# A change to a kernel

A Trainium2 kernel in Tile for eight cores. Each change is traced through the code before it is run; then its result is given, and at the end why.

## The inputs

From the reference program:

~~~python
kernel_name = 'mk_adj_resnorm_d1_adj_r2_1f7e69'
_drawn_inputs = setup_float32
def setup_float32(seed: int=0):
    np.random.seed(seed)
    _w = jnp.asarray
    def _rec_inputs():
        import jax
        import jax.numpy as jnp
        _gk = jax.random.key(0)
        x = -0.0001071 + 1.001 * jax.random.normal(jax.random.fold_in(_gk, 1), (8, 1500, 64), jnp.float32)
        _w = (1.0 + jnp.arange(1500, dtype=jnp.float32)) ** (-0.5)
        _w = _w / _w.mean()
        _pij = jnp.clip(0.0106667 * _w[:, None] * _w[None, :], 0.0, 1.0)
        _a = jax.random.uniform(jax.random.fold_in(_gk, 2), (8, 1500, 1500)) < _pij
        _af = _a.astype(jnp.float32)
        adj = _af
        return (x, adj)
    x, adj = _rec_inputs()
    def _L0_gnn_setup():
        import jax, jax.numpy as jnp
        import numpy as np
        B, N, F = (2, 1500, 64)
        H, OUT, ATT = (4, 16, 16)
        DENSITY = 0.01
        key = jax.random.key(0)
        ks = jax.random.split(key, 6)
        h = jax.random.normal(ks[0], (B, N, F), dtype=jnp.float32)
        a = (jax.random.uniform(ks[1], (B, N, N)) < DENSITY).astype(jnp.float32)
        glorot = lambda k, shape: jax.random.uniform(k, shape, jnp.float32, -1.0, 1.0) * jnp.sqrt(6.0 / (shape[-2] + shape[-1]))
        kernel = glorot(ks[2], (H, F, OUT))
        attention_kernel = glorot(ks[3], (H, F, ATT))
        attention_kernel_2 = glorot(ks[4], (H, F, ATT))
        bias = jax.random.normal(ks[5], (1, 1, H, OUT), dtype=jnp.float32) * 0.01
        return {'h': h, 'a': a, 'kernel': kernel, 'attention_kernel': attention_kernel, 'attention_kernel_2': attention_kernel_2, 'bias': bias}
    _L0_gnn_all = _L0_gnn_setup()
    _L0_gnn_in = {k: v for k, v in _L0_gnn_all.items() if k in ('kernel', 'attention_kernel', 'attention_kernel_2', 'bias')}
    del _L0_gnn_all
    return {'x': x, 'adj': adj, 'L0_gnn_kernel': _L0_gnn_in['kernel'], 'L0_gnn_attention_kernel': _L0_gnn_in['attention_kernel'], 'L0_gnn_attention_kernel_2': _L0_gnn_in['attention_kernel_2'], 'L0_gnn_bias': _L0_gnn_in['bias']}
def setup_float32(seed=0):
    import zlib
    import numpy as np
    out = dict(_drawn_inputs(seed))
    spreads = {}
    factors = {'L0_gnn_bias': 7.56}
    for name, (base, spread) in spreads.items():
        noise = np.random.default_rng([zlib.crc32(name.encode()), seed]).standard_normal(out[name].shape)
        drawn = base * np.exp(spread * noise) if base else spread * noise
        out[name] = jnp.asarray(drawn.astype(out[name].dtype))
    for name, factor in factors.items():
        out[name] = (out[name] * factor).astype(out[name].dtype)
    return out
def setup_inputs():
    return {k: jnp.asarray(v).astype(jnp.bfloat16) for k, v in setup_float32(0).items()}
~~~

## The kernel

This version passes the check below.

~~~python
import concourse.bass as bass
import concourse.tile as tile
from concourse import mybir
F32 = mybir.dt.float32
BF16 = mybir.dt.bfloat16
ACTF = mybir.ActivationFunctionType
OP = mybir.AluOpType
AX = mybir.AxisListType
ET = mybir.EngineType
N = 1500
NT = 12
CH = [(0, 512), (512, 512), (1024, 476)]
MS = [min(128 * t, N - 128) for t in range(NT)]
PSC = 2.0 ** -11
ESC = 0.2 / PSC
def input_shard_spec():
    b = ("core_a", "core_b", "hbm")
    return {"x": (b, None, None), "adj": (b, None, None)}
def _units():
    pats = {
        0: [2, 2, "ft0", 2, 2, "fo1", 2, 2, "ft1", 2, 2, "fo2", 2, 2, "ft2", 2, 2, 2, "fs1", 2, 2, 2, "fs2",
            2, 2, 2, 1, 2, 2, 2, 1, 2],
        1: [2, 2, 1, 2, 2, 2, 1, 2, 2, 2, "T0", 2, 2, 2, 1, 2, 2, 2, 1, 2, 2, 2, 1, 2, 2, 2, 1, 2],
        2: [2, 2, 1, 2, 2, 2, 1, 2, 2, 2, "T1", 2, 2, 2, 1, 2, 2, 2, 1, 2, 2, 2, 1, 2, 2, 2, 1, 2],
    }
    units = []
    for c in range(3):
        heads = [(t, h) for t in range(NT) for h in (0, 2, 1, 3)]
        for it in pats[c]:
            if isinstance(it, int):
                take, heads = heads[:it], heads[it:]
                if take:
                    units.append(("H", c, take))
            elif it[0] == "T":
                units.append(("T", int(it[1])))
            else:
                units.append(("P", it[:2], int(it[2])))
        while heads:
            take, heads = heads[:2], heads[2:]
            units.append(("H", c, take))
    return units
def kernel(tc, ins, outs):
    nc = tc.nc
    x, adj = ins["x"], ins["adj"]
    kern, k1, k2, bias = (ins["L0_gnn_kernel"], ins["L0_gnn_attention_kernel"],
                          ins["L0_gnn_attention_kernel_2"], ins["L0_gnn_bias"])
    out = outs[0]
    with (
        tc.sbuf_pool(name="const", bufs=1) as cp,
        tc.sbuf_pool(name="work", bufs=3) as wp,
        tc.sbuf_pool(name="fin", bufs=2) as fp,
        tc.psum_pool(name="z2", bufs=3) as z2p,
        tc.psum_pool(name="z1", bufs=1) as z1p,
        tc.psum_pool(name="ap", bufs=1) as ap_,
        tc.manual_schedule(engines={ET.PE, ET.Activation, ET.DVE}),
    ):
        xn = cp.tile([128, 3, 4, 64], BF16, name="xn")
        ws = cp.tile([65, 4, 32], BF16, name="ws")
        wo = cp.tile([65, 4, 32], BF16, name="wo")
        wf = cp.tile([65, 4, 32], BF16, name="wf")
        nc.vector.memset(ws[:], 0.0)
        nc.vector.memset(wo[:], 0.0)
        nc.vector.memset(wf[:], 0.0)
        nc.sync.dma_start(out=xn[:, 0:2].rearrange("p c j f -> p c (j f)"),
                          in_=x[0, 0:1024, :].rearrange("(c p j) f -> p c (j f)", c=2, j=4))
        nc.sync.dma_start(out=wo[0:64, :, 0:16], in_=k2[:, :, :].rearrange("h f d -> f h d"))
        nc.sync.dma_start(out=ws[0:64, :, 0:16], in_=k1[:, :, :].rearrange("h f d -> f h d"))
        nc.sync.dma_start(out=xn[0:119, 2], in_=x[0, 1024:1500, :].rearrange("(p j) f -> p j f", j=4))
        nc.gpsimd.dma_start(out=wf[0:64, :, 0:16], in_=kern[:, :, :].rearrange("h f d -> f h d"))
        nc.gpsimd.dma_start(out=wf[64:65, :, 0:16], in_=bias[0, :, :, :])
        at = cp.tile([128, NT, 1504], BF16, name="at")
        atx = cp.tile([128, NT, 16], BF16, name="atx")
        first = [(0, 1), (1, 4), (4, 8), (8, 11)]
        rest = [(0, 4), (4, 8), (8, 11)]
        for ci, (n0, n1) in enumerate(((0, 512), (512, 1024), (1024, 1488))):
            for b0, b1 in (first if ci == 0 else rest):
                nc.sync.dma_start_transpose(out=at[:, b0:b1, n0:n1], in_=adj[0, n0:n1, 128 * b0:128 * b1])
            nc.sync.dma_start_transpose(out=at[:, 11:12, n0:n1], in_=adj[0, n0:n1, N - 128:N])
        nc.sync.dma_start_transpose(out=atx[:, 0:11, :], in_=adj[0, N - 16:N, 0:1408])
        nc.sync.dma_start_transpose(out=atx[:, 11:12, :], in_=adj[0, N - 16:N, N - 128:N])
        warm = cp.tile([128, 512], BF16, name="warm")
        nc.vector.memset(warm[:], 0.0)
        idb = cp.tile([128, 128], BF16, name="idb")
        nc.gpsimd.memset(idb[:], 0.0)
        nc.gpsimd.affine_select(out=idb[:], in_=idb[:], compare_op=OP.not_equal, fill=1.0, base=0,
                                pattern=[[-1, 128]], channel_multiplier=1)
        cc4 = cp.tile([128, 4], F32, name="cc4")
        nc.gpsimd.memset(cc4[:], 0.0)
        nc.gpsimd.affine_select(out=cc4[:], in_=cc4[:], compare_op=OP.not_equal, fill=-1.0625, base=-16,
                                pattern=[[-32, 4]], channel_multiplier=1)
        nc.gpsimd.tensor_copy(at[:, :, 1488:1500], atx[:, :, 4:16])
        ccol = cp.tile([128, 1], F32, name="ccol")
        nc.vector.reduce_sum(ccol[:], cc4[:], axis=AX.X)
        mask = [cp.tile([128, 1], F32, name=f"mask{i}") for i in range(2)]
        for i in range(2):
            for q in range(4):
                nc.vector.memset(mask[i][32 * q:32 * q + 32], 1.0 if q % 2 == i else 0.0)
        eshift = cp.tile([128, 1], F32, name="eshift")
        nc.vector.memset(eshift[:], ESC)
        epsc = cp.tile([128, 1], F32, name="epsc")
        nc.vector.memset(epsc[:], 1e-5)
        mhalf = cp.tile([128, 4], F32, name="mhalf")
        nc.vector.memset(mhalf[:], -0.5)
        nc.vector.memset(wo[64:65, :, 16:17], 1.0)
        nc.vector.memset(wf[64:65, :, 16:17], 1.0)
        xT = [cp.tile([65, 512], BF16, name=f"xT{c}") for c in range(3)]
        for c in range(3):
            nc.vector.memset(xT[c][64:65, :], 1.0)
        tb = cp.tile([65, 128], BF16, name="tb")
        fs1 = [cp.tile([128, 512], BF16, name=f"fs1{c}") for c in range(3)]
        fs2 = [cp.tile([128, 512], BF16, name=f"fs2{c}") for c in range(3)]
        fo = [[cp.tile([128, 512], BF16, name=f"fo{i}{c}") for c in range(3)] for i in range(2)]
        ft = [cp.tile([128, 4, 4, 32], BF16, name=f"ft{c}") for c in range(3)]
        res = [cp.tile([128, 4, 64], BF16, name=f"res{c}") for c in range(3)]
        nc.gpsimd.memset(res[2][:], 0.0)
        tl = cp.tile([128, 1], F32, name="tl")
        nc.scalar.activation(tl[:], epsc[:], ACTF.Exp, scale=-1.0)
        def flat(wt_):
            return wt_[:].rearrange("f h d -> f (h d)")
        wz = z2p.tile([128, 2, 512], F32, name="wz", tag="z2")
        def fill(n):
            for i in range(n):
                nc.tensor.matmul(wz[:, i % 2, :], lhsT=warm[:, 0:128], rhs=warm[:], start=True, stop=True)
        fill(6)
        pta = z1p.tile([64, 2, 128], BF16, name="pta", tag="z1")
        ptb = z2p.tile([64, 2, 128], BF16, name="ptb", tag="z2")
        pt12 = ap_.tile([64, 2, 4, 128], BF16, name="pt12", tag="agg")
        def trx(c, pt, js):
            w4 = CH[c][1] // 4
            for i, j in enumerate(js):
                nc.tensor.transpose(pt[:, i, 0:w4], xn[0:w4, c, j, :], idb[0:w4, 0:w4])
        def evx(eng, c, pt, js):
            w4 = CH[c][1] // 4
            o = xT[c][0:64, 0:4 * w4].rearrange("f (p j) -> f j p", j=4)[:, js[0]:js[-1] + 1]
            eng(o, pt[:, 0:len(js), 0:w4])
        def proj(dst, w_, c):
            w = CH[c][1]
            nc.tensor.matmul(dst[:, 0:w], lhsT=flat(w_), rhs=xT[c][:, 0:w], start=True, stop=True)
        def mkfs2(c):
            w = CH[c][1]
            nc.gpsimd.tensor_scalar(fs2[c][:, 0:w], fs1[c][:, 0:w], 0.25, ccol[:], OP.mult, OP.add)
        trx(0, pta, (0, 1))
        trx(0, ptb, (2, 3))
        trx(1, pt12[:, 0], range(4))
        evx(nc.vector.tensor_copy, 0, pta, (0, 1))
        evx(nc.scalar.copy, 0, ptb, (2, 3))
        pp0 = z2p.tile([128, 512], F32, name="pp0", tag="z2")
        pp1 = z1p.tile([128, 512], F32, name="pp1", tag="z1")
        proj(pp0, ws, 0)
        proj(pp1, wo, 0)
        trx(2, pt12[:, 1], range(4))
        nc.scalar.mul(fs1[0][:], pp0[:], PSC)
        nc.vector.tensor_scalar_mul(fo[0][0][:, 0:128], pp1[:, 0:128], mask[0][:])
        nc.vector.tensor_scalar_mul(fo[1][0][:, 0:128], pp1[:, 0:128], mask[1][:])
        mkfs2(0)
        def late0():
            nc.scalar.activation(fo[0][0][:, 128:512], pp1[:, 128:512], ACTF.Copy, scale=mask[0][:])
            nc.scalar.activation(fo[1][0][:, 128:512], pp1[:, 128:512], ACTF.Copy, scale=mask[1][:])
            evx(nc.scalar.copy, 1, pt12[:, 0], range(4))
            nc.vector.tensor_scalar_mul(tb[64:65, :], wf[64:65].rearrange("f h d -> f (h d)"), 1e-30)
        units = _units()
        U = len(units)
        s1 = [k for k, u in enumerate(units) if u[0] == "H" and len(u[2]) == 1]
        onact = set(s1[:-1])
        st = [dict() for _ in units]
        agg = [None] * 3
        asb = [None] * 3
        pending = []
        def mslice(t):
            if t < 11:
                return t // 4, 128 * (t % 4)
            return 2, MS[11] - 1024
        def emit_S(k):
            u = units[k]
            if u[0] == "H":
                _, c, hs = u
                w = CH[c][1]
                z = (z2p if len(hs) == 2 else z1p).tile([128, len(hs), 512], F32, name="z", tag=f"z{len(hs)}")
                st[k]["z"] = z
                for i, (t, h) in list(enumerate(hs)) * (3 if 1 < k < 14 else 2 if 1 < k < 28 else 1):
                    fc, o = mslice(t)
                    nc.tensor.matmul(z[:, i, 0:w], lhsT=fo[h % 2][fc][64 * (h // 2):64 * (h // 2) + 64, o:o + 128],
                                     rhs=fs1[c][64 * (h // 2):64 * (h // 2) + 64, 0:w], start=True, stop=True)
            elif u[0] == "P":
                z = z1p.tile([128, 512], F32, name="pz", tag="z1")
                st[k]["z"] = z
                if u[1] == "ft":
                    g = u[2]
                    for q in range(4):
                        fc, o = mslice(4 * g + q)
                        nc.tensor.matmul(z[:, 128 * q:128 * q + 128], lhsT=xT[fc][:, o:o + 128], rhs=flat(wf),
                                         start=True, stop=True)
                else:
                    proj(z, wo if u[1] == "fo" else ws, u[2])
            else:
                c = u[1]
                T = z1p.tile([128, 4, 4, 32], BF16, name="T", tag="z1")
                st[k]["z"] = T
                transT(c, T)
        def amask(k):
            _, c, hs = units[k]
            n0, w = CH[c]
            t0, t1 = hs[0][0], hs[-1][0]
            a = at[:, t0:t1 + 1, n0:n0 + w]
            if len(hs) == 2 and t0 == t1:
                a = a.broadcast_to((128, 2, w))
            return a
        def emit_relu(k):
            _, c, hs = units[k]
            w = CH[c][1]
            z = st[k]["z"]
            if k in onact:
                nc.scalar.activation(z[:, :, 0:w], z[:, :, 0:w], ACTF.Relu)
            else:
                nc.vector.scalar_tensor_tensor(z[:, :, 0:w], z[:, :, 0:w], 0.0, amask(k), OP.max, OP.add)
        def emit_S2(k):
            _, c, hs = units[k]
            w = CH[c][1]
            z = st[k]["z"]
            for i, (t, h) in enumerate(hs):
                fc, o = mslice(t)
                nc.tensor.matmul(z[:, i, 0:w], lhsT=fo[h % 2][fc][64 * (h // 2):64 * (h // 2) + 64, o:o + 128],
                                 rhs=fs2[c][64 * (h // 2):64 * (h // 2) + 64, 0:w], start=False, stop=True, skip_group_check=True)
        def emit_exp(k):
            _, c, hs = units[k]
            w = CH[c][1]
            z = st[k]["z"]
            L = len(hs)
            wt = wp.tile([128, L, 512], BF16, name="wt", tag=f"wt{L}", bufs=12 if L == 2 else 5)
            if k in onact:
                w0 = wp.tile([128, L, 512], BF16, name="w0", tag="w0", bufs=2)
                nc.scalar.activation(w0[:, :, 0:w], z[:, :, 0:w], ACTF.Exp, scale=ESC, bias=eshift[:])
                nc.gpsimd.tensor_tensor(wt[:, :, 0:w], w0[:, :, 0:w], amask(k), OP.mult)
            else:
                nc.scalar.activation(wt[:, :, 0:w], z[:, :, 0:w], ACTF.Exp, scale=ESC)
            st[k]["wt"] = wt
            for i, (t, h) in enumerate(hs):
                pending.append((k, c, t, h, wt[:, i, 0:w]))
        def emit_G(item):
            k, c, t, h, wv = item
            w = CH[c][1]
            if agg[c] is None:
                agg[c] = ap_.tile([128, 512], F32, name="agg", tag="agg")
                nc.tensor.matmul(agg[c][:, 0:w], lhsT=tb[64:65, :], rhs=xT[c][64:65, 0:w], start=True, stop=False,
                                 skip_group_check=True)
            if t == 11:
                lhsT = ft[2][:, 3, h, :]
            else:
                lhsT = ft[t // 4][:, t % 4, h, :]
            nc.tensor.matmul(agg[c][32 * h:32 * h + 32, 0:w], lhsT=lhsT, rhs=wv, start=False,
                             stop=(t == NT - 1), skip_group_check=True)
        def emit_asb(c):
            w = CH[c][1]
            asb[c] = fp.tile([128, 512], BF16, name="asb")
            nc.vector.tensor_copy(asb[c][:, 0:w], agg[c][:, 0:w])
        def transT(c, T):
            n0, w = CH[c]
            for j in range(4):
                nc.tensor.transpose(T[0:w // 4, j].rearrange("p h d -> p (h d)"),
                                    asb[c][:, 0:w].rearrange("q (p j) -> q j p", j=4)[:, j, :], idb[:])
        fin = {}
        def fin_start(c, T):
            P = CH[c][1] // 4
            f = fin[c] = dict(T=T, P=P)
            f["rc"] = fp.tile([128, 16, 1], F32, name="rc")
            f["y"] = fp.tile([128, 4, 64], F32, name="y")
            f["bs"] = fp.tile([128, 4, 6], F32, name="bs")
            f["mv"] = fp.tile([128, 4, 2], F32, name="mv")
            f["rs"] = fp.tile([128, 4], F32, name="rs")
        def fin_rc(c):
            f = fin[c]
            P = f["P"]
            f["Tm"] = f["T"][0:P].rearrange("p j h d -> p (j h) d")
            nc.vector.reciprocal(f["rc"][0:P], f["Tm"][:, :, 16:17])
        def fin_y(c, eng):
            f = fin[c]
            P, y = f["P"], f["y"]
            yv = y[0:P].rearrange("p j (h d) -> p (j h) d", h=4)
            nc.vector.scalar_tensor_tensor(yv, f["Tm"][:, :, 0:16], 0.0, f["rc"][0:P].broadcast_to((P, 16, 16)),
                                           OP.max, OP.mult)
            eng.tensor_tensor(y[0:P], y[0:P], xn[0:P, c], OP.add)
        def fin_stats(c):
            f = fin[c]
            P = f["P"]
            for j in range(4):
                nc.vector.bn_stats(f["bs"][0:P, j], f["y"][0:P, j])
            for j in range(4):
                nc.vector.bn_aggr(f["mv"][0:P, j], f["bs"][0:P, j])
        def fin_out(c, eng):
            f = fin[c]
            P, y, mv, rs = f["P"], f["y"], f["mv"], f["rs"]
            if c < 2:
                nc.gpsimd.tensor_tensor(rs[0:P], mv[0:P, :, 1], epsc[0:P].broadcast_to((P, 4)), OP.add)
                nc.gpsimd.tensor_tensor(rs[0:P], rs[0:P], mhalf[0:P], OP.pow)
            else:
                nc.scalar.activation(rs[0:P], mv[0:P, :, 1], ACTF.Sqrt, bias=epsc[0:P])
            eng.tensor_tensor(y[0:P], y[0:P], mv[0:P, :, 0:1].broadcast_to((P, 4, 64)), OP.subtract)
            if c == 2:
                nc.vector.reciprocal(rs[0:P], rs[0:P])
            eng.tensor_tensor(res[c][0:P], y[0:P], rs[0:P].rearrange("p (j o) -> p j o", o=1).broadcast_to((P, 4, 64)),
                              OP.mult)
        every = [cp.tile([128, 8, 256], BF16, name=f"every{c}") for c in range(3)]
        def exchange(c):
            n0, w = CH[c]
            with tc.collective(replica_groups=[list(range(8))], shared_outs=[every[c][:]], sems=1) as cc:
                (recv,) = cc.sems
                inc = cc.remote_dma_broadcast_einops(every[c][:], res[c][:].rearrange("p j d -> p (j d)"),
                                                     remote_sem=recv, repeat="R p f -> S p R f")
                cc.wait_inc(recv, inc, acquire=[every[c][:]])
            nc.sync.dma_start(out=out[:, n0:n0 + w, :].rearrange("b (p j) d -> p b (j d)", j=4),
                              in_=every[c][0:w // 4])
        last = {c: max(k for k, u in enumerate(units) if u[0] == "H" and u[1] == c) for c in range(3)}
        flushed = -1
        stage = {}
        heldS = []
        def is_z1(k):
            return units[k][0] != "H" or len(units[k][2]) == 1
        def is_act(k):
            return 0 <= k < U and k in onact
        emit_S(0)
        emit_S(1)
        emit_S(2)
        late0()
        for k in range(U + 6):
            kind = units[k][0] if k < U else None
            if kind == "H" and k not in onact:
                emit_relu(k)
            if k in stage:
                stage[k]()
            for c in range(3):
                if flushed >= c and asb[c] is None:
                    if k >= last[c] + 4:
                        emit_asb(c)
            if kind == "H":
                if not is_act(k):
                    emit_S2(k)
                    emit_exp(k)
            elif kind == "P":
                _, what, c = units[k]
                z = st[k]["z"]
                if what == "ft":
                    nc.scalar.copy(ft[c][:].rearrange("p t h d -> p (t h d)"), z[:])
                    if c == 0:
                        evx(nc.vector.tensor_copy, 2, pt12[:, 1], range(4))
                    if c == 2:
                        nc.gpsimd.memset(ft[2][0:36, 3], 0.0)
                else:
                    w = CH[c][1]
                    if what == "fo":
                        nc.scalar.activation(fo[0][c][:, 0:w], z[:, 0:w], ACTF.Copy, scale=mask[0][:])
                        nc.scalar.activation(fo[1][c][:, 0:w], z[:, 0:w], ACTF.Copy, scale=mask[1][:])
                    else:
                        nc.scalar.mul(fs1[c][:, 0:w], z[:, 0:w], PSC)
                        mkfs2(c)
            elif kind == "T":
                c = units[k][1]
                fin_start(c, st[k]["z"])
                fin_rc(c)
                stage[k + 1] = lambda c=c: fin_y(c, nc.gpsimd)
                stage[k + 3] = lambda c=c: fin_stats(c)
                stage[k + 4] = lambda c=c: (fin_out(c, nc.gpsimd), exchange(c))
            if is_act(k + 1):
                emit_relu(k + 1)
            while heldS:
                emit_S(heldS.pop())
            if is_act(k - 1):
                emit_S2(k - 1)
                emit_exp(k - 1)
            if k == last[2]:
                nc.scalar.activation(tl[:], eshift[:], ACTF.Sqrt)
            if k + 3 < U and not is_z1(k + 3):
                if is_act(k):
                    heldS.append(k + 3)
                else:
                    emit_S(k + 3)
            if 2 < k + 2 < U and is_z1(k + 2):
                emit_S(k + 2)
            def ready(it):
                lag = 3 if it[0] in onact else 2
                c = it[1]
                return it[0] + lag <= k and (c == 0 or asb[c - 1] is not None)
            if k + 1 >= U or is_z1(k + 1) or any(last[c] + 3 <= k <= last[c] + 4 for c in range(3)):
                while pending and ready(pending[0]):
                    c = pending[0][1]
                    emit_G(pending.pop(0))
                    if not any(it[1] == c for it in pending) and k >= last[c] + 2:
                        flushed = c
        if asb[2] is None:
            emit_asb(2)
        T = z1p.tile([128, 4, 4, 32], BF16, name="T", tag="z1")
        transT(2, T)
        fin_start(2, T)
        fin_rc(2)
        fin_y(2, nc.vector)
        fin_stats(2)
        fin_out(2, nc.vector)
        exchange(2)
~~~

## The check

Each version is built for the chip and then run in the instruction-level simulator with its race detector on. The run must end, and the outputs must be finite and agree with the reference within bounds. A version can fail by a data race, a semaphore race, a deadlock, NaN or inf, wrong values, a read of memory that it has not written, or a refusal by the build. The simulator fills memory that was never written with NaN and refuses most reads of bytes that still belong to an earlier tile. Tile gives a tile its slot at its first write; tiles of one tag take their slots in the order in which the code first writes them, while other ready work may be reordered; a deadlock over slots is found when the kernel is built.

## Change 1, to the kernel above

~~~diff
--- before.py
+++ after.py
@@ -9,7 +9,9 @@
 ET = mybir.EngineType
 N = 1500
 NT = 12
-CH = [(0, 512), (512, 512), (1024, 476)]
+CH = [(0, 464, 4), (464, 464, 4), (928, 444, 4), (1372, 128, 1)]
+NC_ = len(CH)
+MCH = [(0, 512), (512, 512), (1024, 476)]
 MS = [min(128 * t, N - 128) for t in range(NT)]
 PSC = 2.0 ** -11
 ESC = 0.2 / PSC
@@ -18,26 +20,25 @@
     return {"x": (b, None, None), "adj": (b, None, None)}
 def _units():
     pats = {
-        0: [2, 2, "ft0", 2, 2, "fo1", 2, 2, "ft1", 2, 2, "fo2", 2, 2, "ft2", 2, 2, 2, "fs1", 2, 2, 2, "fs2",
-            2, 2, 2, 1, 2, 2, 2, 1, 2],
-        1: [2, 2, 1, 2, 2, 2, 1, 2, 2, 2, "T0", 2, 2, 2, 1, 2, 2, 2, 1, 2, 2, 2, 1, 2, 2, 2, 1, 2],
-        2: [2, 2, 1, 2, 2, 2, 1, 2, 2, 2, "T1", 2, 2, 2, 1, 2, 2, 2, 1, 2, 2, 2, 1, 2, 2, 2, 1, 2],
+        0: [2, 2, "ft0", 2, 2, "fo1", 2, 2, "ft1", 2, 2, "x3", 2, 2, "fo2", 2, 2, "ft2", 2, 2, "fs1", 2, 2, 2, "fs2",
+            2, 2, 2, "fs3", 2, 2, 2, 2],
+        1: [1, 2, 2, 2, 1, 2, 2, 2, "T0", 2, 2, 2, 1, 2, 2, 2, 1, 2, 2, 2, 1, 2, 2, 2, 1, 2, 2, 2],
+        2: [1, 2, 2, 2, 1, 2, 2, 2, "T1", 2, 2, 2, 1, 2, 2, 2, 1, 2, 2, 2, 1, 2, 2, 2, 1, 2, 2, 2],
+        3: [8, 8, 8, 8, "T2", 8, 8],
     }
     units = []
-    for c in range(3):
+    for c in range(NC_):
         heads = [(t, h) for t in range(NT) for h in (0, 2, 1, 3)]
         for it in pats[c]:
             if isinstance(it, int):
                 take, heads = heads[:it], heads[it:]
-                if take:
-                    units.append(("H", c, take))
+                assert len(take) == it, (c, it)
+                units.append(("H", c, take))
             elif it[0] == "T":
                 units.append(("T", int(it[1])))
             else:
-                units.append(("P", it[:2], int(it[2])))
-        while heads:
-            take, heads = heads[:2], heads[2:]
-            units.append(("H", c, take))
+                units.append(("P", it[:-1], int(it[-1])))
+        assert not heads, (c, len(heads))
     return units
 def kernel(tc, ins, outs):
     nc = tc.nc
@@ -54,25 +55,28 @@
         tc.psum_pool(name="ap", bufs=1) as ap_,
         tc.manual_schedule(engines={ET.PE, ET.Activation, ET.DVE}),
     ):
-        xn = cp.tile([128, 3, 4, 64], BF16, name="xn")
+        xa = cp.tile([128, 3, 4, 64], BF16, name="xa")
+        x3 = cp.tile([128, 1, 64], BF16, name="x3")
+        xn = [xa[:, 0], xa[:, 1], xa[:, 2], x3[:]]
         ws = cp.tile([65, 4, 32], BF16, name="ws")
         wo = cp.tile([65, 4, 32], BF16, name="wo")
         wf = cp.tile([65, 4, 32], BF16, name="wf")
         nc.vector.memset(ws[:], 0.0)
         nc.vector.memset(wo[:], 0.0)
         nc.vector.memset(wf[:], 0.0)
-        nc.sync.dma_start(out=xn[:, 0:2].rearrange("p c j f -> p c (j f)"),
-                          in_=x[0, 0:1024, :].rearrange("(c p j) f -> p c (j f)", c=2, j=4))
+        nc.sync.dma_start(out=xa[0:116, 0:2].rearrange("p c j f -> p c (j f)"),
+                          in_=x[0, 0:928, :].rearrange("(c p j) f -> p c (j f)", c=2, j=4))
         nc.sync.dma_start(out=wo[0:64, :, 0:16], in_=k2[:, :, :].rearrange("h f d -> f h d"))
         nc.sync.dma_start(out=ws[0:64, :, 0:16], in_=k1[:, :, :].rearrange("h f d -> f h d"))
-        nc.sync.dma_start(out=xn[0:119, 2], in_=x[0, 1024:1500, :].rearrange("(p j) f -> p j f", j=4))
+        nc.sync.dma_start(out=xa[0:111, 2], in_=x[0, 928:1372, :].rearrange("(p j) f -> p j f", j=4))
+        nc.gpsimd.dma_start(out=x3[:, 0], in_=x[0, 1372:1500, :])
         nc.gpsimd.dma_start(out=wf[0:64, :, 0:16], in_=kern[:, :, :].rearrange("h f d -> f h d"))
         nc.gpsimd.dma_start(out=wf[64:65, :, 0:16], in_=bias[0, :, :, :])
         at = cp.tile([128, NT, 1504], BF16, name="at")
         atx = cp.tile([128, NT, 16], BF16, name="atx")
         first = [(0, 1), (1, 4), (4, 8), (8, 11)]
         rest = [(0, 4), (4, 8), (8, 11)]
-        for ci, (n0, n1) in enumerate(((0, 512), (512, 1024), (1024, 1488))):
+        for ci, (n0, n1) in enumerate(((0, 464), (464, 928), (928, 1376), (1376, 1488))):
             for b0, b1 in (first if ci == 0 else rest):
                 nc.sync.dma_start_transpose(out=at[:, b0:b1, n0:n1], in_=adj[0, n0:n1, 128 * b0:128 * b1])
             nc.sync.dma_start_transpose(out=at[:, 11:12, n0:n1], in_=adj[0, n0:n1, N - 128:N])
@@ -103,16 +107,18 @@
         nc.vector.memset(mhalf[:], -0.5)
         nc.vector.memset(wo[64:65, :, 16:17], 1.0)
         nc.vector.memset(wf[64:65, :, 16:17], 1.0)
-        xT = [cp.tile([65, 512], BF16, name=f"xT{c}") for c in range(3)]
-        for c in range(3):
-            nc.vector.memset(xT[c][64:65, :], 1.0)
+        xT = cp.tile([65, N], BF16, name="xT")
+        for n0, w in ((0, 464), (464, 560), (1024, 476)):
+            nc.vector.memset(xT[64:65, n0:n0 + w], 1.0)
         tb = cp.tile([65, 128], BF16, name="tb")
-        fs1 = [cp.tile([128, 512], BF16, name=f"fs1{c}") for c in range(3)]
-        fs2 = [cp.tile([128, 512], BF16, name=f"fs2{c}") for c in range(3)]
+        fs1 = [cp.tile([128, 512], BF16, name=f"fs1{c}") for c in range(NC_)]
+        fs2 = [cp.tile([128, 512], BF16, name=f"fs2{c}") for c in range(NC_)]
         fo = [[cp.tile([128, 512], BF16, name=f"fo{i}{c}") for c in range(3)] for i in range(2)]
         ft = [cp.tile([128, 4, 4, 32], BF16, name=f"ft{c}") for c in range(3)]
-        res = [cp.tile([128, 4, 64], BF16, name=f"res{c}") for c in range(3)]
-        nc.gpsimd.memset(res[2][:], 0.0)
+        res = [cp.tile([128, CH[c][2], 64], BF16, name=f"res{c}") for c in range(NC_)]
+        for c in range(3):
+            nc.gpsimd.memset(res[c][96:128], 0.0)
+        fox = [cp.tile([128, 512], BF16, name=f"fox{c}") for c in range(3)]
         tl = cp.tile([128, 1], F32, name="tl")
         nc.scalar.activation(tl[:], epsc[:], ACTF.Exp, scale=-1.0)
         def flat(wt_):
@@ -126,16 +132,15 @@
         ptb = z2p.tile([64, 2, 128], BF16, name="ptb", tag="z2")
         pt12 = ap_.tile([64, 2, 4, 128], BF16, name="pt12", tag="agg")
         def trx(c, pt, js):
-            w4 = CH[c][1] // 4
+            P = CH[c][1] // CH[c][2]
             for i, j in enumerate(js):
-                nc.tensor.transpose(pt[:, i, 0:w4], xn[0:w4, c, j, :], idb[0:w4, 0:w4])
+                nc.tensor.transpose(pt[:, i, 0:P], xn[c][0:P, j, :], idb[0:P, 0:P])
         def evx(eng, c, pt, js):
-            w4 = CH[c][1] // 4
-            o = xT[c][0:64, 0:4 * w4].rearrange("f (p j) -> f j p", j=4)[:, js[0]:js[-1] + 1]
-            eng(o, pt[:, 0:len(js), 0:w4])
-        def proj(dst, w_, c):
-            w = CH[c][1]
-            nc.tensor.matmul(dst[:, 0:w], lhsT=flat(w_), rhs=xT[c][:, 0:w], start=True, stop=True)
+            n0, w, J = CH[c]
+            o = xT[0:64, n0:n0 + w].rearrange("f (p j) -> f j p", j=J)[:, js[0]:js[-1] + 1]
+            eng(o, pt[:, 0:len(js), 0:w // J])
+        def proj(dst, w_, n0, w):
+            nc.tensor.matmul(dst[:, 0:w], lhsT=flat(w_), rhs=xT[:, n0:n0 + w], start=True, stop=True)
         def mkfs2(c):
             w = CH[c][1]
             nc.gpsimd.tensor_scalar(fs2[c][:, 0:w], fs1[c][:, 0:w], 0.25, ccol[:], OP.mult, OP.add)
@@ -146,60 +151,71 @@
         evx(nc.scalar.copy, 0, ptb, (2, 3))
         pp0 = z2p.tile([128, 512], F32, name="pp0", tag="z2")
         pp1 = z1p.tile([128, 512], F32, name="pp1", tag="z1")
-        proj(pp0, ws, 0)
-        proj(pp1, wo, 0)
+        proj(pp0, ws, 0, 464)
+        proj(pp1, wo, 0, 384)
         trx(2, pt12[:, 1], range(4))
-        nc.scalar.mul(fs1[0][:], pp0[:], PSC)
+        nc.scalar.mul(fs1[0][:, 0:464], pp0[:, 0:464], PSC)
         nc.vector.tensor_scalar_mul(fo[0][0][:, 0:128], pp1[:, 0:128], mask[0][:])
         nc.vector.tensor_scalar_mul(fo[1][0][:, 0:128], pp1[:, 0:128], mask[1][:])
         mkfs2(0)
         def late0():
+            evx(nc.scalar.copy, 1, pt12[:, 0], range(4))
+            proj(pp1[:, 384:512], wo, 384, 128)
             nc.scalar.activation(fo[0][0][:, 128:512], pp1[:, 128:512], ACTF.Copy, scale=mask[0][:])
             nc.scalar.activation(fo[1][0][:, 128:512], pp1[:, 128:512], ACTF.Copy, scale=mask[1][:])
-            evx(nc.scalar.copy, 1, pt12[:, 0], range(4))
             nc.vector.tensor_scalar_mul(tb[64:65, :], wf[64:65].rearrange("f h d -> f (h d)"), 1e-30)
         units = _units()
         U = len(units)
         s1 = [k for k, u in enumerate(units) if u[0] == "H" and len(u[2]) == 1]
-        onact = set(s1[:-1])
+        onact = set(s1)
         st = [dict() for _ in units]
-        agg = [None] * 3
-        asb = [None] * 3
+        agg = [None] * NC_
+        asb = [None] * NC_
         pending = []
         def mslice(t):
             if t < 11:
                 return t // 4, 128 * (t % 4)
             return 2, MS[11] - 1024
+        def zt(L):
+            if L == 8:
+                return z2p.tile([128, 8, 128], F32, name="z", tag="z2")
+            return (z2p if L == 2 else z1p).tile([128, L, 512], F32, name="z", tag=f"z{L}")
         def emit_S(k):
             u = units[k]
             if u[0] == "H":
                 _, c, hs = u
                 w = CH[c][1]
-                z = (z2p if len(hs) == 2 else z1p).tile([128, len(hs), 512], F32, name="z", tag=f"z{len(hs)}")
+                z = zt(len(hs))
                 st[k]["z"] = z
-                for i, (t, h) in list(enumerate(hs)) * (3 if 1 < k < 14 else 2 if 1 < k < 28 else 1):
+                for i, (t, h) in list(enumerate(hs)) * (3 if 1 < k < 6 else 2 if 1 < k < 12 else 1):
                     fc, o = mslice(t)
                     nc.tensor.matmul(z[:, i, 0:w], lhsT=fo[h % 2][fc][64 * (h // 2):64 * (h // 2) + 64, o:o + 128],
                                      rhs=fs1[c][64 * (h // 2):64 * (h // 2) + 64, 0:w], start=True, stop=True)
             elif u[0] == "P":
-                z = z1p.tile([128, 512], F32, name="pz", tag="z1")
-                st[k]["z"] = z
+                if u[1] != "x":
+                    z = z1p.tile([128, 512], F32, name="pz", tag="z1")
+                    st[k]["z"] = z
                 if u[1] == "ft":
                     g = u[2]
                     for q in range(4):
-                        fc, o = mslice(4 * g + q)
-                        nc.tensor.matmul(z[:, 128 * q:128 * q + 128], lhsT=xT[fc][:, o:o + 128], rhs=flat(wf),
+                        m0 = MS[4 * g + q]
+                        nc.tensor.matmul(z[:, 128 * q:128 * q + 128], lhsT=xT[:, m0:m0 + 128], rhs=flat(wf),
                                          start=True, stop=True)
+                elif u[1] == "x":
+                    z = st[k]["z"] = z1p.tile([64, 1, 128], BF16, name="pt3", tag="z1")
+                    trx(3, z, (0,))
+                elif u[1] == "fo":
+                    proj(z, wo, *MCH[u[2]])
                 else:
-                    proj(z, wo if u[1] == "fo" else ws, u[2])
+                    proj(z, ws, *CH[u[2]][:2])
             else:
                 c = u[1]
-                T = z1p.tile([128, 4, 4, 32], BF16, name="T", tag="z1")
+                T = z1p.tile([128, CH[c][2], 4, 32], BF16, name="T", tag="z1")
                 st[k]["z"] = T
                 transT(c, T)
         def amask(k):
             _, c, hs = units[k]
-            n0, w = CH[c]
+            n0, w, _ = CH[c]
             t0, t1 = hs[0][0], hs[-1][0]
             a = at[:, t0:t1 + 1, n0:n0 + w]
             if len(hs) == 2 and t0 == t1:
@@ -212,7 +228,14 @@
             if k in onact:
                 nc.scalar.activation(z[:, :, 0:w], z[:, :, 0:w], ACTF.Relu)
             else:
-                nc.vector.scalar_tensor_tensor(z[:, :, 0:w], z[:, :, 0:w], 0.0, amask(k), OP.max, OP.add)
+                L = len(hs)
+                if L == 8:
+                    parts = [(z[:, 4 * i:4 * i + 4], at[:, hs[4 * i][0]:hs[4 * i][0] + 1, CH[c][0]:CH[c][0] + w]
+                              .broadcast_to((128, 4, w))) for i in range(2)]
+                else:
+                    parts = [(z[:, :, 0:w], amask(k))]
+                for zv, am in parts:
+                    nc.vector.scalar_tensor_tensor(zv, zv, 0.0, am, OP.max, OP.add)
         def emit_S2(k):
             _, c, hs = units[k]
             w = CH[c][1]
@@ -226,7 +249,7 @@
             w = CH[c][1]
             z = st[k]["z"]
             L = len(hs)
-            wt = wp.tile([128, L, 512], BF16, name="wt", tag=f"wt{L}", bufs=12 if L == 2 else 5)
+            wt = wp.tile([128, L, w if L == 8 else 512], BF16, name="wt", tag=f"wt{L}", bufs={1: 5, 2: 12, 8: 6}[L])
             if k in onact:
                 w0 = wp.tile([128, L, 512], BF16, name="w0", tag="w0", bufs=2)
                 nc.scalar.activation(w0[:, :, 0:w], z[:, :, 0:w], ACTF.Exp, scale=ESC, bias=eshift[:])
@@ -241,7 +264,7 @@
             w = CH[c][1]
             if agg[c] is None:
                 agg[c] = ap_.tile([128, 512], F32, name="agg", tag="agg")
-                nc.tensor.matmul(agg[c][:, 0:w], lhsT=tb[64:65, :], rhs=xT[c][64:65, 0:w], start=True, stop=False,
+                nc.tensor.matmul(agg[c][:, 0:w], lhsT=tb[64:65, :], rhs=xT[64:65, CH[c][0]:CH[c][0] + w], start=True, stop=False,
                                  skip_group_check=True)
             if t == 11:
                 lhsT = ft[2][:, 3, h, :]
@@ -252,21 +275,21 @@
         def emit_asb(c):
             w = CH[c][1]
             asb[c] = fp.tile([128, 512], BF16, name="asb")
-            nc.vector.tensor_copy(asb[c][:, 0:w], agg[c][:, 0:w])
+            (nc.vector.tensor_copy if c == 3 else nc.scalar.copy)(asb[c][:, 0:w], agg[c][:, 0:w])
         def transT(c, T):
-            n0, w = CH[c]
-            for j in range(4):
-                nc.tensor.transpose(T[0:w // 4, j].rearrange("p h d -> p (h d)"),
-                                    asb[c][:, 0:w].rearrange("q (p j) -> q j p", j=4)[:, j, :], idb[:])
+            n0, w, J = CH[c]
+            for j in range(J):
+                nc.tensor.transpose(T[0:w // J, j].rearrange("p h d -> p (h d)"),
+                                    asb[c][:, 0:w].rearrange("q (p j) -> q j p", j=J)[:, j, :], idb[:])
         fin = {}
         def fin_start(c, T):
-            P = CH[c][1] // 4
-            f = fin[c] = dict(T=T, P=P)
-            f["rc"] = fp.tile([128, 16, 1], F32, name="rc")
-            f["y"] = fp.tile([128, 4, 64], F32, name="y")
-            f["bs"] = fp.tile([128, 4, 6], F32, name="bs")
-            f["mv"] = fp.tile([128, 4, 2], F32, name="mv")
-            f["rs"] = fp.tile([128, 4], F32, name="rs")
+            P, J = CH[c][1] // CH[c][2], CH[c][2]
+            f = fin[c] = dict(T=T, P=P, J=J)
+            f["rc"] = fp.tile([128, 4 * J, 1], F32, name="rc")
+            f["y"] = fp.tile([128, J, 64], F32, name="y")
+            f["bs"] = fp.tile([128, J, 6], F32, name="bs")
+            f["mv"] = fp.tile([128, J, 2], F32, name="mv")
+            f["rs"] = fp.tile([128, J], F32, name="rs")
         def fin_rc(c):
             f = fin[c]
             P = f["P"]
@@ -274,42 +297,42 @@
             nc.vector.reciprocal(f["rc"][0:P], f["Tm"][:, :, 16:17])
         def fin_y(c, eng):
             f = fin[c]
-            P, y = f["P"], f["y"]
+            P, y, J = f["P"], f["y"], f["J"]
             yv = y[0:P].rearrange("p j (h d) -> p (j h) d", h=4)
-            nc.vector.scalar_tensor_tensor(yv, f["Tm"][:, :, 0:16], 0.0, f["rc"][0:P].broadcast_to((P, 16, 16)),
+            nc.vector.scalar_tensor_tensor(yv, f["Tm"][:, :, 0:16], 0.0, f["rc"][0:P].broadcast_to((P, 4 * J, 16)),
                                            OP.max, OP.mult)
-            eng.tensor_tensor(y[0:P], y[0:P], xn[0:P, c], OP.add)
+            eng.tensor_tensor(y[0:P], y[0:P], xn[c][0:P], OP.add)
         def fin_stats(c):
             f = fin[c]
             P = f["P"]
-            for j in range(4):
+            for j in range(f["J"]):
                 nc.vector.bn_stats(f["bs"][0:P, j], f["y"][0:P, j])
-            for j in range(4):
+            for j in range(f["J"]):
                 nc.vector.bn_aggr(f["mv"][0:P, j], f["bs"][0:P, j])
         def fin_out(c, eng):
             f = fin[c]
-            P, y, mv, rs = f["P"], f["y"], f["mv"], f["rs"]
-            if c < 2:
-                nc.gpsimd.tensor_tensor(rs[0:P], mv[0:P, :, 1], epsc[0:P].broadcast_to((P, 4)), OP.add)
+            P, y, mv, rs, J = f["P"], f["y"], f["mv"], f["rs"], f["J"]
+            if c < 3:
+                nc.gpsimd.tensor_tensor(rs[0:P], mv[0:P, :, 1], epsc[0:P].broadcast_to((P, J)), OP.add)
                 nc.gpsimd.tensor_tensor(rs[0:P], rs[0:P], mhalf[0:P], OP.pow)
+                eng.tensor_tensor(y[0:P], y[0:P], mv[0:P, :, 0:1].broadcast_to((P, J, 64)), OP.subtract)
+                eng.tensor_tensor(res[c][0:P], y[0:P],
+                                  rs[0:P].rearrange("p (j o) -> p j o", o=1).broadcast_to((P, J, 64)), OP.mult)
             else:
                 nc.scalar.activation(rs[0:P], mv[0:P, :, 1], ACTF.Sqrt, bias=epsc[0:P])
-            eng.tensor_tensor(y[0:P], y[0:P], mv[0:P, :, 0:1].broadcast_to((P, 4, 64)), OP.subtract)
-            if c == 2:
                 nc.vector.reciprocal(rs[0:P], rs[0:P])
-            eng.tensor_tensor(res[c][0:P], y[0:P], rs[0:P].rearrange("p (j o) -> p j o", o=1).broadcast_to((P, 4, 64)),
-                              OP.mult)
-        every = [cp.tile([128, 8, 256], BF16, name=f"every{c}") for c in range(3)]
+                nc.vector.tensor_scalar(res[c][0:P, 0], y[0:P, 0], mv[0:P, 0, 0:1], rs[0:P], OP.subtract, OP.mult)
+        every = [cp.tile([128, 8, 64 * CH[c][2]], BF16, name=f"every{c}") for c in range(NC_)]
         def exchange(c):
-            n0, w = CH[c]
+            n0, w, J = CH[c]
             with tc.collective(replica_groups=[list(range(8))], shared_outs=[every[c][:]], sems=1) as cc:
                 (recv,) = cc.sems
                 inc = cc.remote_dma_broadcast_einops(every[c][:], res[c][:].rearrange("p j d -> p (j d)"),
                                                      remote_sem=recv, repeat="R p f -> S p R f")
                 cc.wait_inc(recv, inc, acquire=[every[c][:]])
-            nc.sync.dma_start(out=out[:, n0:n0 + w, :].rearrange("b (p j) d -> p b (j d)", j=4),
-                              in_=every[c][0:w // 4])
-        last = {c: max(k for k, u in enumerate(units) if u[0] == "H" and u[1] == c) for c in range(3)}
+            nc.sync.dma_start(out=out[:, n0:n0 + w, :].rearrange("b (p j) d -> p b (j d)", j=J),
+                              in_=every[c][0:w // J])
+        last = {c: max(k for k, u in enumerate(units) if u[0] == "H" and u[1] == c) for c in range(NC_)}
         flushed = -1
         stage = {}
         heldS = []
@@ -327,10 +350,6 @@
                 emit_relu(k)
             if k in stage:
                 stage[k]()
-            for c in range(3):
-                if flushed >= c and asb[c] is None:
-                    if k >= last[c] + 4:
-                        emit_asb(c)
             if kind == "H":
                 if not is_act(k):
                     emit_S2(k)
@@ -338,18 +357,22 @@
             elif kind == "P":
                 _, what, c = units[k]
                 z = st[k]["z"]
-                if what == "ft":
+                if what == "x":
+                    evx(nc.scalar.copy, 3, z, (0,))
+                elif what == "ft":
                     nc.scalar.copy(ft[c][:].rearrange("p t h d -> p (t h d)"), z[:])
                     if c == 0:
                         evx(nc.vector.tensor_copy, 2, pt12[:, 1], range(4))
                     if c == 2:
                         nc.gpsimd.memset(ft[2][0:36, 3], 0.0)
                 else:
-                    w = CH[c][1]
                     if what == "fo":
-                        nc.scalar.activation(fo[0][c][:, 0:w], z[:, 0:w], ACTF.Copy, scale=mask[0][:])
-                        nc.scalar.activation(fo[1][c][:, 0:w], z[:, 0:w], ACTF.Copy, scale=mask[1][:])
+                        w = MCH[c][1]
+                        nc.scalar.copy(fox[c][:, 0:w], z[:, 0:w])
+                        for i in range(2):
+                            nc.gpsimd.tensor_scalar(fo[i][c][:, 0:w], fox[c][:, 0:w], mask[i][:], None, OP.mult)
                     else:
+                        w = CH[c][1]
                         nc.scalar.mul(fs1[c][:, 0:w], z[:, 0:w], PSC)
                         mkfs2(c)
             elif kind == "T":
@@ -366,7 +389,10 @@
             if is_act(k - 1):
                 emit_S2(k - 1)
                 emit_exp(k - 1)
-            if k == last[2]:
+            for c in range(NC_):
+                if flushed >= c and asb[c] is None and k >= last[c] + 3:
+                    emit_asb(c)
+            if k == last[3]:
                 nc.scalar.activation(tl[:], eshift[:], ACTF.Sqrt)
             if k + 3 < U and not is_z1(k + 3):
                 if is_act(k):
@@ -379,19 +405,19 @@
                 lag = 3 if it[0] in onact else 2
                 c = it[1]
                 return it[0] + lag <= k and (c == 0 or asb[c - 1] is not None)
-            if k + 1 >= U or is_z1(k + 1) or any(last[c] + 3 <= k <= last[c] + 4 for c in range(3)):
+            if k + 1 >= U or is_z1(k + 1) or any(last[c] + 2 <= k <= last[c] + 3 for c in range(NC_)):
                 while pending and ready(pending[0]):
                     c = pending[0][1]
                     emit_G(pending.pop(0))
                     if not any(it[1] == c for it in pending) and k >= last[c] + 2:
                         flushed = c
-        if asb[2] is None:
-            emit_asb(2)
-        T = z1p.tile([128, 4, 4, 32], BF16, name="T", tag="z1")
-        transT(2, T)
-        fin_start(2, T)
-        fin_rc(2)
-        fin_y(2, nc.vector)
-        fin_stats(2)
-        fin_out(2, nc.vector)
-        exchange(2)
+        if asb[3] is None:
+            emit_asb(3)
+        T = z1p.tile([128, 1, 4, 32], BF16, name="T", tag="z1")
+        transT(3, T)
+        fin_start(3, T)
+        fin_rc(3)
+        fin_y(3, nc.vector)
+        fin_stats(3)
+        fin_out(3, nc.vector)
+        exchange(3)
~~~

### Trace

1. Hunks in the diff's order:
   - `CH` becomes four chunks, (0,464,4), (464,464,4), (928,444,4), (1372,128,1). `MCH` keeps the old three for `fo`.
   - `_units`: new patterns, a unit "x3", units of 8 heads, and asserts.
   - `xn` becomes a list over `xa` and `x3`; DMA bounds change; the adjacency transposes are recut.
   - The three `xT[c]` become one `xT` [65,1500]. `fs1`, `fs2`, `res` and `every` gain a fourth entry; `fox` is new.
   - Startup: `proj(pp1, wo, 0, 384)`, with `proj(pp1[:, 384:512], wo, 384, 128)` moved into `late0`.
   - `onact` takes all single units. `zt` gives [128,8,128] on tag z2. The relu is split per bank. `wt8` is added.
   - `transT`, `fin_start`, `fin_y`, `fin_stats`, `fin_out` and `exchange` take J. The sqrt path moves to chunk 3.
   - Main loop: an "x" branch, `fo` through `fox` and GpSimd, and `emit_asb` one trip earlier and lower down.

2. Do the unit asserts hold? Chunk 0 has 2+2+2+2+2+2+2+3+3+4 = 24 twos, 48 heads. Chunks 1 and 2 each have 6 ones and 21 twos, 6+42 = 48. Chunk 3 has 6 eights, 48. "ft0"[:-1] is "ft" and "x3"[:-1] is "x". Every `take` is full, so no assert fires.

3. Input cover. 928 = 2·116·4 fills `xa[0:116, 0:2]`; 444 = 111·4 fills `xa[0:111, 2]`; 1372 to 1500 is 128 rows for `x3`. The transpose cuts are 464, 464, 448 and 112 rows, all multiples of 16, and end at 1488. `atx` supplies 1488 to 1500. The adjacency columns are complete.

4. PSUM space. [128,8,128] F32 is 4096 bytes, two banks, equal to [128,2,512]. Tag z2 takes 3·2 = 6 banks, z1 one and agg one: 8 of 8. This fits.

5. Startup on tag z1, pool `z1p` with bufs=1. First writes in code order are `pta` (transposes), `pp1` (`proj(pp1, wo, 0, 384)`), then the next z1 tile. Units 0 and 1 are `2, 2`, so `emit_S(0)` and `emit_S(1)` use z2. Unit 2 is "ft0", so `emit_S(2)` executes `z = z1p.tile([128, 512], F32, name="pz", tag="z1")` and four matmuls into it. The calls stand as `emit_S(0)`, `emit_S(1)`, `emit_S(2)`, `late0()`; no hunk alters these four lines.

6. When does `pp1` give up its slot? After its last accessor. Before the change, `late0` touched `pp1` only through `nc.scalar.activation(fo[0][0][:, 128:512], pp1[:, 128:512], ...)` and its twin. Those run on ACT, which nothing holds behind the ft0 matmul: their inputs came from an earlier PE matmul. PE waited for ACT, and ACT could proceed.

7. Now `late0` also holds `proj(pp1[:, 384:512], wo, 384, 128)`, a PE write to `pp1`. It is issued after the ft0 matmuls, and `tc.manual_schedule(engines={ET.PE, ET.Activation, ET.DVE})` pins PE to code order. Can PE reach it? The first ft0 matmul is `pz`'s first write and needs the single z1 slot. The slot waits for `pp1`'s accessors, among them this projection and the two activations that read its columns. The projection stands behind the ft0 matmul on PE. The cycle is: ft0 matmul → release of `pp1` → late projection → PE order → ft0 matmul.

8. Could something break the cycle? A second slot could, but `z1p` has bufs=1 and `pz` carries tag z1 explicitly. Could the late projection be pulled forward? The Trainium skill's page on TensorE lets only LDWEIGHTS move ahead and keeps MATMULs in program order; the pinned schedule forbids the move at build time too. Nothing opens the cycle.

9. A second question on the same lines: does ft0 have its operand? For q=3, `m0 = MS[3]` = 384, so `lhsT=xT[:, 384:512]`. Rows 0:64 of columns 464 to 511 are written by `evx(nc.scalar.copy, 1, pt12[:, 0], range(4))`, the first line of `late0`, which follows `emit_S(2)` in code. Chunk 0's evacuations stop at column 464. At its place ft0 reads 48 columns that nobody has written. This is a fault that a simulation would meet, if the build got that far. Later cases: ft1 reads 512 to 1023 with `m0` up to 896, needing chunk 2's columns from 928, which come from the DVE `evx` in the ft0 trip k=2. ft1 is unit 8, issued at k=6, so it is covered.

10. Chunk 3 accumulation. For L=8, four S matmuls per bank each carry `start=True`: columns 0, 128, 256 and 384. The Trainium skill's page on PSUM says such a matmul clears the bits of the whole 2 KiB bank over its quadrants. After the fourth, only columns 384 to 511 are set. `emit_S2` uses `start=False`, so heads 0, 2 and 1 of each t are overwritten with 0.25·s·PSC − 1.0625 instead of being added to relu plus mask. Exp at scale 409.6 then gives about exp(−435) = 0, leaving those heads only the `tb` term, relu(bias). That is finite and wrong for nodes 1372 to 1499. This fault too lies behind the build.

11. Other new operands. `fox` to `fo` on GpSimd reads SBUF only, so it is legal. `res[c][96:128]` is cleared and then 0:116 or 0:111 is written, leaving defined tails for the broadcast. The final `tensor_scalar` takes two F32 [P,1] scalars of one dtype. "x3" writes `pt3` [64,1,128] BF16, and its evacuation to `xT[0:64, 1372:1500]` precedes both fo2 and ft2. These close.

12. Ranking. The slot cycle of step 7 is formed by fixed PE order and a one-slot tag, on every schedule, and is found while the kernel is built. The unwritten columns of step 9 and the cleared bits of step 10 need a run. The forecast is a deadlock over the z1 slot at startup.

Verdict before the run: it deadlocks (chance of passing: 3 in 100).

### Result

The version deadlocked.

~~~text
concourse.bass_interp.DeadlockException: Deadlock detected!
Tile pz_259 (needed by I-260, InstMatmult from kernel.py::202) is waiting for a slot of tag 'z1' of pool 'z1' (bufs=1); all of that tag's slots are held by pp1_238.
If the tiles on a line above must be live at the same time, raise bufs= for their tag or give some of them another tag.
Core 0, ins I-261, InstMatmult from kernel.py::202 deadlocked waiting for instruction I-260, InstMatmult from kernel.py::202 to start in instruction I-261
Core 0, ins I-262, InstMatmult from kernel.py::202 deadlocked waiting for instruction I-261, InstMatmult from kernel.py::202 to start in instruction I-262
Core 0, ins I-264, InstTensorCopy from kernel.py::141 deadlocked waiting for instruction I-263, InstMatmult from kernel.py::202 to complete in instruction I-264
Core 0, ins I-265, InstMatmult from kernel.py::143 deadlocked waiting for instruction I-264, InstTensorCopy from kernel.py::141 to complete in instruction I-265
Core 0, ins I-265, InstMatmult from kernel.py::143 deadlocked waiting for instruction I-263, InstMatmult from kernel.py::202 to start in instruction I-265
Core 0, ins I-266, InstActivation from kernel.py::164 deadlocked waiting for instruction I-265, InstMatmult from concourse/ker
~~~

## Trying a fix

Step 7's cycle: `pz_259` (I-260) wants the one z1 slot held by `pp1_238`, whose projection I-265 follows on PE. The message is cut there. Running `late0()` before `emit_S(2)` breaks the cycle and cures step 9. Step 10 needs one opening write per bank, like `agg`'s.

~~~diff
--- before.py
+++ after.py
@@ -188,8 +188,13 @@
                 z = zt(len(hs))
                 st[k]["z"] = z
+                if len(hs) == 8:
+                    for b in range(2):
+                        nc.tensor.matmul(z[:, 4 * b:4 * b + 4].rearrange("p i w -> p (i w)"), lhsT=warm[:, 0:128],
+                                         rhs=warm[:], start=True, stop=False, skip_group_check=True)
                 for i, (t, h) in list(enumerate(hs)) * (3 if 1 < k < 6 else 2 if 1 < k < 12 else 1):
                     fc, o = mslice(t)
                     nc.tensor.matmul(z[:, i, 0:w], lhsT=fo[h % 2][fc][64 * (h // 2):64 * (h // 2) + 64, o:o + 128],
-                                     rhs=fs1[c][64 * (h // 2):64 * (h // 2) + 64, 0:w], start=True, stop=True)
+                                     rhs=fs1[c][64 * (h // 2):64 * (h // 2) + 64, 0:w], start=len(hs) != 8,
+                                     stop=True, skip_group_check=len(hs) == 8)
             elif u[0] == "P":
                 if u[1] != "x":
@@ -343,6 +348,6 @@
         emit_S(0)
         emit_S(1)
+        late0()
         emit_S(2)
-        late0()
         for k in range(U + 6):
             kind = units[k][0] if k < U else None
~~~

The late projection now precedes ft0, so `pp1` can be released, and columns 464 to 511 of `xT` are written before ft0 reads them. A zero matmul opens each bank of an eight-head tile; its bits stay set through both score passes, so all heads accumulate. No tile is added: PSUM stays at 8 banks. The remaining risk lies in code no run has reached, chiefly the fourth exchange and the one-row-group shapes of chunk 3; it looks moderate. Chance of passing: 80 in 100.

The patched version failed with a data race.

~~~text
concourse.bass_interp.WorkerRaceCondition: Worker process crashed during simulation: 2 (exit code 1), 3 (exit code 1), 5 (exit code 1), 8 (exit code 1)
Worker 2 raised bass_rust.PsumBankConflict: PSUM bank conflict (core 1): PE WRITE(z_1137) and the earlier PE WRITE(z_1137) both use PSUM bank 0, partitions 0-31, and nothing orders them: the earlier instruction is PE instruction #972 and engine PE is only synchronized with PE instructions through #960. PSUM collision: two Tensor Engine matmuls from different row tiles (stationary operands at SBUF partitions 0 and 64, tiling mode 64x128) write the same PSUM bank quadrant (partitions 0-127 and 0-127) without ordering. The PE array runs different row tiles of one tiling mode concurrently; on trn2 [cut]
[cut]
~~~

### A second try, on top of the first

The build now passes, so the slot cycle is gone and a fault it hid shows. The message, cut after its trn2 remark, names two unordered PE writes to `z_1137` in bank 0, operands at partitions 0 and 64. That is likely an eight-head tile, the only score tile whose banks hold several heads. `heads` runs 0, 2, 1, 3, and `64 * (h // 2)` puts 0 and 1 on the row tile at 0, 2 and 3 on that at 64. Four 128-column heads share a 2 KiB bank, so both row tiles write it, in `emit_S` and `emit_S2`. Queue order does not separate them. Let each bank's score matmuls come from one row tile: head-major order over two t puts heads 0 and 1 in the first, 2 and 3 in the second. Every column pair then takes mask rows t and t+1, which `amask(k)` gives.

~~~diff
--- before.py
+++ after.py
@@ -30,4 +30,6 @@
     for c in range(NC_):
         heads = [(t, h) for t in range(NT) for h in (0, 2, 1, 3)]
+        if c == 3:
+            heads = [(t + s, h) for t in range(0, NT, 2) for h in range(4) for s in range(2)]
         for it in pats[c]:
             if isinstance(it, int):
@@ -236,6 +238,5 @@
                 L = len(hs)
                 if L == 8:
-                    parts = [(z[:, 4 * i:4 * i + 4], at[:, hs[4 * i][0]:hs[4 * i][0] + 1, CH[c][0]:CH[c][0] + w]
-                              .broadcast_to((128, 4, w))) for i in range(2)]
+                    parts = [(z[:, 2 * i:2 * i + 2], amask(k)) for i in range(4)]
                 else:
                     parts = [(z[:, :, 0:w], amask(k))]
~~~

In each bank all score matmuls of both passes now come from one row tile, and heads on the other row tile write the other bank. The zero matmul spans the whole array, another tiling mode, much as the `tb` matmul and the aggregation matmuls already mix modes in `agg`. Each unit still holds eight heads, each head meets t=11 last, and `pending` carries (t, h), so aggregation stays right. What remains is the unrun tail: the fourth exchange and the bounds. Chance of passing: 83 in 100.

The patched version passed the check.

The check passes: the slot cycle is gone, and with one row tile per score bank the PSUM conflict does not return; it was not run on a chip. The patch cures both faults. No run tested the zero matmuls alone, so step 10's fault stays traced, not shown. What is given up: ft0 now waits behind `late0`'s copy and projection too, and chunk 3 gains two zero matmuls per unit, 12 in all, and two more relu instructions on DVE per unit.

## Why change 1 failed

The first rule comes from the message and the code: in a pinned PE order, no access of a tile may be, or depend on, a PE instruction placed at or after the first PE write of the next tile on its one-slot tag. An access on another engine may come later in the code if neither it nor anything ahead of it in that engine's pinned order depends on such an instruction. Before the change `late0` only read `pp1`, on ACT, and its `evx` wrote the separate tile `xT[1]`, which ft0 does not read.

A second edge closes the same ring. The fourth ft0 matmul reads `xT[:, 384:512]` and the copy writes columns from 464, so the copy waits for that matmul and the late projection waits for the copy.

The second rule, from the conflict report and the Trainium skill's page on PSUM: matmuls from different row tiles of one tiling mode need an order between them before they write one bank and quadrant, and PE queue order is not one. Before the change a score tile gave each head 512 fp32 columns, a whole bank, so no bank of a score tile took heads from both halves.

On a chip. The build stops while the instructions are being ordered, so no program exists and nothing reaches a chip.

The trace in hindsight. Steps 7 and 9 hold, and step 7 decided the result. It left out the extra edge, which follows from step 9's read of columns 464 to 511. The forecast of step 9 was not run; the reordered calls remove that early read. Step 10's cleared bits were not run either: from the first try on, a zero matmul opens each bank and the eight-head scores carry no start flag. Step 10 missed that one bank took heads 0, 2, 1 and 3, hence both 64-row halves. The run of the first try stopped on such a pair of row tiles, and the patched version gives heads 0 and 1 one bank, heads 2 and 3 the other.

To carry over. When a matmul into an existing PSUM tile is moved later under a pinned PE order, check that no tile of the same one-slot tag is first written before it. When separate buffers are merged into one, check also which earlier-issued reads now overlap the later write. When several heads are packed into one PSUM bank, check that their operands start on the same row tile, or that something other than queue order separates them, and that one start flag does not clear the bits of another head that has yet to accumulate.
